# Splitting of the Q and K projections into bf16 parts: the middle part moved from GpSimd to ScalarE, and the parts buffer doubled

A Trainium2 kernel in raw Bass, reviewed for correctness before it was run.

## The reference

~~~python
import numpy as np
import jax
import jax.numpy as jnp
def _softmax(x, axis=-1):
    return jax.nn.softmax(x, axis=axis)
def _gelu(x):
    return jax.nn.gelu(x, approximate=True)
def _silu(x):
    return jax.nn.silu(x)
def _sigmoid(x):
    return jax.nn.sigmoid(x)
def _layernorm(x, axis=-1, eps=1e-05):
    m = jnp.mean(x, axis=axis, keepdims=True)
    v = jnp.var(x, axis=axis, keepdims=True)
    return (x - m) / jnp.sqrt(v + eps)
def _scatter_add(tgt, idx, src, axis=0):
    return tgt.at[idx].add(src)
def _segment_sum(src, seg, n):
    return jax.ops.segment_sum(src, seg, n)
kernel_name = 'mk_macaron_d1_jaxref_r8_251d3d'
def setup_inputs(seed: int=0):
    np.random.seed(seed)
    _w = jnp.asarray
    def _L0_attn_setup():
        import jax, jax.numpy as jnp
        import numpy as np
        B, T, C, H = (2, 256, 128, 16)
        R = 32
        LORA_SCALE = 0.5
        HD = C // H
        def lora_linear(x, w, b, la, lb):
            return x @ w.T + b + LORA_SCALE * (x @ la.T @ lb.T)
        key = jax.random.key(seed)
        ks = jax.random.split(key, 8)
        std = 0.02
        return {'x': jax.random.normal(ks[0], (B, T, C), jnp.float32), 'w_attn': jax.random.normal(ks[1], (3 * C, C), jnp.float32) * std, 'b_attn': jnp.zeros((3 * C,), jnp.float32), 'la_attn': jax.random.normal(ks[2], (R, C), jnp.float32) * std, 'lb_attn': jax.random.normal(ks[3], (3 * C, R), jnp.float32) * std, 'w_proj': jax.random.normal(ks[4], (C, C), jnp.float32) * std, 'b_proj': jnp.zeros((C,), jnp.float32), 'la_proj': jax.random.normal(ks[5], (R, C), jnp.float32) * std, 'lb_proj': jax.random.normal(ks[6], (C, R), jnp.float32) * std}
    _L0_attn_in = _L0_attn_setup()
    def _L0_ffn_setup():
        import jax, jax.numpy as jnp
        import numpy as np
        NUM_EXPERTS = 8
        IN_FEATURES = 128
        HIDDEN_FEATURES = 512
        GATE_DIM = 16
        EPS = 0.0001
        key = jax.random.key(seed)
        ks = jax.random.split(key, 7)
        hidden_states = jax.random.normal(ks[0], (1, 256, IN_FEATURES), dtype=jnp.float32)
        wg_red = jax.random.normal(ks[1], (GATE_DIM, IN_FEATURES), dtype=jnp.float32) * 0.02
        wg = jax.random.normal(ks[2], (NUM_EXPERTS, GATE_DIM), dtype=jnp.float32)
        w1 = jax.random.uniform(ks[3], (NUM_EXPERTS, IN_FEATURES, HIDDEN_FEATURES), dtype=jnp.float32)
        b1 = jax.random.uniform(ks[4], (NUM_EXPERTS, HIDDEN_FEATURES), dtype=jnp.float32)
        w2 = jax.random.uniform(ks[5], (NUM_EXPERTS, HIDDEN_FEATURES, IN_FEATURES), dtype=jnp.float32)
        b2 = jax.random.uniform(ks[6], (NUM_EXPERTS, IN_FEATURES), dtype=jnp.float32)
        return {'hidden_states': hidden_states, 'wg_red': wg_red, 'wg': wg, 'w1': w1, 'b1': b1, 'w2': w2, 'b2': b2}
    _L0_ffn_in = _L0_ffn_setup()
    _d = {'L0_attn_x': _L0_attn_in['x'], 'L0_attn_w_attn': _L0_attn_in['w_attn'], 'L0_attn_b_attn': _L0_attn_in['b_attn'], 'L0_attn_la_attn': _L0_attn_in['la_attn'], 'L0_attn_lb_attn': _L0_attn_in['lb_attn'], 'L0_attn_w_proj': _L0_attn_in['w_proj'], 'L0_attn_b_proj': _L0_attn_in['b_proj'], 'L0_attn_la_proj': _L0_attn_in['la_proj'], 'L0_attn_lb_proj': _L0_attn_in['lb_proj'], 'L0_ffn_wg_red': _L0_ffn_in['wg_red'], 'L0_ffn_wg': _L0_ffn_in['wg'], 'L0_ffn_w1': _L0_ffn_in['w1'], 'L0_ffn_b1': _L0_ffn_in['b1'], 'L0_ffn_w2': _L0_ffn_in['w2'], 'L0_ffn_b2': _L0_ffn_in['b2']}
    _x0 = _d['L0_attn_x']
    _d['L0_attn_x'] = jax.random.normal(jax.random.fold_in(jax.random.key(seed), 1), (4, 1024, 128), dtype=_x0.dtype)
    del _x0
    return _d
def reference(L0_attn_x, L0_attn_w_attn, L0_attn_b_attn, L0_attn_la_attn, L0_attn_lb_attn, L0_attn_w_proj, L0_attn_b_proj, L0_attn_la_proj, L0_attn_lb_proj, L0_ffn_wg_red, L0_ffn_wg, L0_ffn_w1, L0_ffn_b1, L0_ffn_w2, L0_ffn_b2):
    def _L0_attn_ref(x, w_attn, b_attn, la_attn, lb_attn, w_proj, b_proj, la_proj, lb_proj):
        import jax, jax.numpy as jnp
        import numpy as np
        B, T, C, H = (2, 256, 128, 16)
        R = 32
        LORA_SCALE = 0.5
        HD = C // H
        def lora_linear(x, w, b, la, lb):
            return x @ w.T + b + LORA_SCALE * (x @ la.T @ lb.T)
        Bsz, Tlen, Cdim = x.shape
        qkv = lora_linear(x, w_attn, b_attn, la_attn, lb_attn)
        q, k, v = jnp.split(qkv, 3, axis=2)
        rs = lambda t: t.reshape(Bsz, Tlen, H, HD).transpose(0, 2, 1, 3)
        q, k, v = (rs(q), rs(k), rs(v))
        att = jnp.einsum('bhqd,bhkd->bhqk', q, k) * (1.0 / np.sqrt(HD))
        causal = jnp.tril(jnp.ones((Tlen, Tlen), dtype=bool))
        att = jnp.where(causal[None, None], att, -jnp.inf)
        att = jax.nn.softmax(att, axis=-1)
        y = jnp.einsum('bhqk,bhkd->bhqd', att, v)
        y = y.transpose(0, 2, 1, 3).reshape(Bsz, Tlen, Cdim)
        return lora_linear(y, w_proj, b_proj, la_proj, lb_proj)
    def _L0_ffn_ref(hidden_states, wg_red, wg, w1, b1, w2, b2):
        import jax, jax.numpy as jnp
        import numpy as np
        NUM_EXPERTS = 8
        IN_FEATURES = 128
        HIDDEN_FEATURES = 512
        GATE_DIM = 16
        EPS = 0.0001
        b, t, c = hidden_states.shape
        x = hidden_states.reshape(-1, c)
        xr = x @ wg_red.T
        wg_unit = wg / jnp.maximum(jnp.linalg.norm(wg, axis=1, keepdims=True), EPS)
        logits = xr @ wg_unit.T
        gates = jax.nn.softmax(logits, axis=1)
        indices_s = jnp.argmax(gates, axis=1)
        scores = jnp.max(gates, axis=1)
        E = wg.shape[0]
        out = jnp.zeros_like(x)
        for e in range(E):
            mask = (indices_s == e).astype(x.dtype)[:, None]
            h = jax.nn.gelu(x @ w1[e] + b1[e], approximate=False)
            out = out + mask * (h @ w2[e] + b2[e])
        out = out * scores[:, None]
        return out.reshape(b, t, c)
    x = L0_attn_x
    x = x + 0.5 * _L0_ffn_ref(_layernorm(x, axis=-1), L0_ffn_wg_red, L0_ffn_wg, L0_ffn_w1, L0_ffn_b1, L0_ffn_w2, L0_ffn_b2)
    x = x + _L0_attn_ref(_layernorm(x, axis=-1), L0_attn_w_attn, L0_attn_b_attn, L0_attn_la_attn, L0_attn_lb_attn, L0_attn_w_proj, L0_attn_b_proj, L0_attn_la_proj, L0_attn_lb_proj)
    x = x + 0.5 * _L0_ffn_ref(_layernorm(x, axis=-1), L0_ffn_wg_red, L0_ffn_wg, L0_ffn_w1, L0_ffn_b1, L0_ffn_w2, L0_ffn_b2)
    return x
_drawn_inputs = setup_inputs
def setup_inputs(seed=0):
    import zlib
    import numpy as np
    out = dict(_drawn_inputs(seed))
    spreads = {'L0_attn_b_attn': (0.0, 0.8), 'L0_attn_b_proj': (0.0, 1.657)}
    factors = {'L0_attn_w_attn': 8.0,
     'L0_attn_la_attn': 8.0,
     'L0_attn_lb_attn': 8.0,
     'L0_attn_w_proj': 8.0,
     'L0_attn_la_proj': 8.0,
     'L0_attn_lb_proj': 8.0,
     'L0_ffn_b1': 4.024,
     'L0_ffn_b2': 22.454}
    for name, (base, spread) in spreads.items():
        noise = np.random.default_rng([zlib.crc32(name.encode()), seed]).standard_normal(out[name].shape)
        drawn = base * np.exp(spread * noise) if base else spread * noise
        out[name] = jnp.asarray(drawn.astype(out[name].dtype))
    for name, factor in factors.items():
        out[name] = (out[name] * factor).astype(out[name].dtype)
    return out
~~~

## The kernel before

This version passed the check below.

Parts that the change does not touch are left out, as marked.

~~~python
from contextlib import ExitStack
import concourse.bass as bass
from concourse import mybir
P = 128
ALU = mybir.AluOpType
ACT = mybir.ActivationFunctionType
F32 = mybir.dt.float32
BF16 = mybir.dt.bfloat16
I32 = mybir.dt.int32
U32 = mybir.dt.uint32
AX_X = mybir.AxisListType.X
LN_EPS = 1e-5
NORM_EPS = 1e-4
LORA_SCALE = 0.5
BRANCH = 0.5
STAGE = 3
LOWEST = -3.0e38
HEADS = 16
G4 = 4
DMA = 16
Q_PARTS = (0, 0, 0, 1, 1, 1, 2)
K_PARTS = (0, 1, 2, 0, 1, 2, 0)
STACK_RUNS = 3
def macaron_kernel(nc, x, w_attn, b_attn, la_attn, lb_attn, w_proj, b_proj, la_proj, lb_proj,
                   wg_red, wg, w1, b1, w2, b2, out):
    B, T, C = x.shape
    N = B * T
    NT = N // P
    NG = NT // G4
    E, _, F = w1.shape
    FK = F // P
    GD = wg.shape[1]
    R = la_attn.shape[0]
    NS = NT + E - 1
    HD = C // HEADS
    SCALE = float(HD) ** -0.5
    QUADS = HEADS // 4
    QT = T // P
    CW = 512
    NCH = T // CW
    DIAG = CW // P
    SR = len(Q_PARTS) * HD
    KR = SR + 3
    STEPS = [(c, j) for c in range(NCH) for j in range(DIAG * (c + 1))]
    NSTEP = len(STEPS)
    CHUNKS = [(i, kc, pr, hh) for i in range(QT) for kc in range(i // DIAG + 1) for pr in range(2) for hh in range(2)]
    NP1 = len(CHUNKS)
    MAX_PER = NP1 // NSTEP
    MAX_LEAD = 6
    MAX_ITEMS = NP1 + 1
    NQ = B * QUADS
    PRING = 3
    assert C == P and NP1 % NSTEP == 0 and NSTEP % PRING == 0 and NT % 8 == 0
    assert NP1 % (N // CW - NCH) == 0 and MAX_PER == 4 and MAX_LEAD % 2 == 0 and DIAG % 2 == 0
    def diag(t):
        c, j = STEPS[t]
        return j >= DIAG * c
    def width(t):
        c, j = STEPS[t]
        return CW - P * max(0, j - DIAG * c)
    NDIAG = sum(diag(t) for t in range(NSTEP))
    with ExitStack() as ctx:
        def sb(name, shape, dt):
            return ctx.enter_context(nc.sbuf_tensor(name, shape, dt))
        def sem(name):
            return ctx.enter_context(nc.semaphore(name))
        def dram(name, shape, dt):
            return nc.dram_tensor(name, shape, dt, kind="Internal").ap()
        ps = ctx.enter_context(nc.psum_tensor("ps", [P, 8, 512], F32))
        x_sb = sb("x_sb", [P, NT, C], F32)
        z_sb = sb("z_sb", [P, NT, C], F32)
        zT = sb("zT", [P, N], F32)
        w1_sb = sb("w1_sb", [P, E, F], F32)
        w2_sb = sb("w2_sb", [P, E, FK, C], F32)
        b1_rows = sb("b1_rows", [P, E * F], BF16)
        b2_rows = sb("b2_rows", [P, E * C], BF16)
        w_all = sb("w_all", [P, 4 * C], F32)
        wgate = sb("wgate", [P, E], F32)
        b_qkv = sb("b_qkv", [P, 3], F32)
        bv_all = sb("bv_all", [P, C], F32)
        bp_all = sb("bp_all", [P, C], F32)
        ident = sb("ident", [P, P], F32)
        ones_bf = sb("ones_bf", [P, P], BF16)
        before = sb("before", [P, P], BF16)
        causal = sb("causal", [P, 512], F32)
        rev = sb("rev", [P, E], F32)
        minus_half = sb("minus_half", [P, NT], F32)
        starts = sb("starts", [1, NS], F32)
        stats = sb("stats", [P, NT, 6], F32)
        lnw = sb("lnw", [P, 6, NT], F32)
        mean = sb("mean", [P, NT], F32)
        rstd = sb("rstd", [P, NT], F32)
        logit = sb("logit", [P, NT, E], F32)
        gtmp = sb("gtmp", [P, NT, E], F32)
        slot_of = sb("slot_of", [P, NT, E], F32)
        gexp = sb("gexp", [P, NT, E], F32)
        gmax = sb("gmax", [P, 3, NT], F32)
        score = sb("score", [P, NT], F32)
        onehot = sb("onehot", [P, NT, E], BF16)
        scanA = sb("scanA", [P, NT // 2 + NT, E], F32)
        scanB = sb("scanB", [P, NT // 2 + NT, E], F32)
        cnt_i = sb("cnt_i", [P, 2, E], I32)
        padA = sb("padA", [P, E // 2 + E], F32)
        padB = sb("padB", [P, E // 2 + E], F32)
        ebase = sb("ebase", [P, E], F32)
        pos_f = sb("pos_f", [P, NT], F32)
        pos = sb("pos", [P, NT], I32)
        ecmp = sb("ecmp", [1, NS, E - 1], F32)
        etab_f = sb("etab_f", [1, NS], F32)
        etab = sb("etab", [1, NS], I32)
        AW = 2 * (4 * 2 * T // 2) + 4 * QT * P + PRING * 4 * CW
        arena = sb("arena", [P, AW], F32)
        def carve(at, words):
            assert at + words <= AW
            return arena[:, at:at + words], at + words
        gath, at = carve(0, NT * C)
        xin, at = carve(at, 4 * C)
        xs, at = carve(at, 2 * P)
        hid, at = carve(at, 2 * F)
        hT, at = carve(at, 2 * F)
        yr, at = carve(at, 4 * C)
        gath = gath.rearrange("p (a c) -> p a c", a=NT)
        xin = xin.rearrange("p (r c) -> p r c", r=4)
        xs = xs.rearrange("p (r c) -> p r c", r=2)
        hid = hid.rearrange("p (r c) -> p r c", r=2)
        hT = hT.rearrange("p (r k c) -> p r k c", r=2, k=FK)
        yr = yr.rearrange("p (r c) -> p r c", r=4)
        q_stk, at = carve(0, 4 * 2 * T // 2)
        k_stk, at = carve(at, 4 * 2 * T // 2)
        v_aug, at = carve(at, 4 * QT * P)
        prob, _ = carve(at, PRING * 4 * CW)
        vf, at = carve(at, 2 * CW)
        rf, at = carve(at, 2 * CW)
        parts, at = carve(at, 3 * CW)
        q_stk = q_stk.bitcast(BF16).rearrange("p (s r t) -> p s r t", s=4, r=2)
        k_stk = k_stk.bitcast(BF16).rearrange("p (s r t) -> p s r t", s=4, r=2)
        v_aug = v_aug.rearrange("p (s j h d) -> p s j h d", s=4, j=QT, h=4)
        prob = prob.rearrange("p (s g h n) -> p s g h n", s=PRING, g=2, h=2)
        vf = vf.rearrange("p (r n) -> p r n", r=2)
        rf = rf.rearrange("p (r n) -> p r n", r=2)
        parts = parts.bitcast(BF16).rearrange("p (r s n) -> p r s n", r=2, s=3)
        v_all = sb("v_all", [P, NT, C], F32)
        yraw = sb("yraw", [P, NCH, CW], F32)
        rden = sb("rden", [P, NCH, DIAG, 4], F32)
        junk = sb("junk", [P, 2, 512], BF16)
        mx = sb("mx", [P, 2, 4, QT], F32)
        mx0 = sb("mx0", [P, 4, QT], F32)
        nm = sb("nm", [4 * QT, 3, P], F32)
        nm_parts = sb("nm_parts", [4 * QT, 3, P], BF16)
        wattn_in, at = carve(at, 3 * C)
        la_in, at = carve(at, C)
        lb_in, at = carve(at, 3 * R)
        wproj_in, at = carve(at, C)
        lap_in, at = carve(at, C)
        lbp_in, at = carve(at, R)
        lbT, at = carve(at, 4 * C)
        wattn_in = wattn_in.rearrange("p (j c) -> p j c", j=3)
        lb_in = lb_in.rearrange("p (j r) -> p j r", j=3)
        la_in, lap_in, lbT = la_in[0:R], lap_in[0:R], lbT[0:R]
        wgred_in = sb("wgred_in", [GD, C], F32)
        wg_in = sb("wg_in", [E, GD], F32)
        wg_sq = sb("wg_sq", [E, GD], F32)
        wg_n = sb("wg_n", [E, 3], F32)
        wg_unit = sb("wg_unit", [E, GD], F32)
        wgT = sb("wgT", [GD, E], F32)
        BF_W = E * (F + C) // P
        bias_in = sb("bias_in", [P, BF_W], F32)
        bias_r = sb("bias_r", [P, 2, BF_W], F32)
        bias_parts = sb("bias_parts", [P, 3, BF_W], BF16)
        slots = dram("slots", [NS * P, C], F32)
        yslots = dram("yslots", [NS * P, C], F32)
        bias_d = dram("bias_d", [3, E * (F + C)], BF16)
        stack_d = dram("stack_d", [2, HEADS, SR, N], BF16)
        nm_d = dram("nm_d", [3, 4 * QT, P], BF16)
        x_dram = x.rearrange("b t c -> (b t) c").rearrange("(a p) c -> p a c", p=P)
        out_dram = out.rearrange("b t c -> (b t) c").rearrange("(a p) c -> p a c", p=P)
        BW1 = E * F // P
        block = ctx.enter_context(nc.Block())
        TILE_STEPS = NS + 3
        FIRST = 8
        LAST = FIRST + 4 * ((NS - FIRST) // 4)
        def tile_steps(eng, step):
            for s in range(FIRST):
                step(s, s % 4, s // 4)
            with eng.Fori(FIRST // 4, LAST // 4) as turn:
                for r in range(4):
                    step(turn * 4 + r, r, turn)
            for s in range(LAST, TILE_STEPS):
                step(s, s % 4, s // 4)
        def runs(s, lag):
            return not isinstance(s, int) or 0 <= s - lag < NS
        def later(s, lag):
            return not isinstance(s, int) or s - lag >= 0
        def per_ring(r):
            return (NS - r + 3) // 4
# ... lines 196 to 199 left out
        CONSTS = 16
# ... lines 201 to 214 left out
        SMALL_LOADS = 9
        wt_put, wt_got = sem("wt_put"), sem("wt_got")
        qk_put, v32_got, hi_got, rest_got, mid_got, parts_done = (
            sem(n) for n in ("qk_put", "v32_got", "hi_got", "rest_got", "mid_got", "parts_done"))
        qk_out = [sem("q_out"), sem("k_out")]
        v_mul, v_got, k_ones, v_ones = sem("v_mul"), sem("v_got"), sem("k_ones"), sem("v_ones")
        stack_in = [sem(f"stack_in{s}") for s in range(4)]
        quad_free, vaug_in = sem("quad_free"), sem("vaug_in")
        max_mul, max_free, max_done = sem("max_mul"), sem("max_free"), sem("max_done")
        nm_pool, nm_done, nm_out, nm_in = sem("nm_pool"), sem("nm_done"), sem("nm_out"), sem("nm_in")
        score_mul = [sem("score_mulA"), sem("score_mulB")]
        exp_done = [sem("exp_doneA"), sem("exp_doneB")]
        causal_done, prob_free, sums_got, turned, rden_done = (
            sem(n) for n in ("causal_done", "prob_free", "sums_got", "turned", "rden_done"))
        pv_free = [sem(f"pv_free{c}") for c in range(NCH)]
        y_ready, yt_put, yt_got, proj_mul, proj_sum, att_added = (
            sem(n) for n in ("y_ready", "yt_put", "yt_got", "proj_mul", "proj_sum", "att_added"))
        passed, passed_pool = sem("passed"), sem("passed_pool")
        OUT_RUN = STACK_RUNS * DMA
        NQK = N // CW
        def quads(eng, quad):
            with eng.Fori(0, B - 1) as b:
                for r in range(QUADS):
                    quad(b, r, b * QUADS + r)
            for r in range(QUADS):
                quad(B - 1, r, (B - 1) * QUADS + r)
        BATCH_STEPS = QUADS * NSTEP
        def score_steps(eng, step, head, tail):
            def at(b, g):
                q, t = divmod(g, NSTEP)
                step(b, q, b * QUADS + q, t)
            for g in range(head):
                at(0, g)
            with eng.Fori(0, B - 1) as b:
                for g in range(head, head + BATCH_STEPS):
                    at(b, g)
            for g in range(head, BATCH_STEPS + tail):
                at(B - 1, g)
        def real(u):
            return not isinstance(u, int) or 0 <= u < NQ
        def max_chunks(t):
            n = MAX_PER * (t + MAX_LEAD)
            ahead, n = (1, n) if n < NP1 else (2, n - NP1)
            return ahead, range(n, n + MAX_PER)
        def first(u):
            return isinstance(u, int) and u == 0
        def chunk_item(u, n):
            return n if first(u) else u * MAX_ITEMS + (n - 1 + (n >= MAX_PER))
        def turn_item(u):
            return (u + 1) * MAX_ITEMS + (MAX_PER - 1 if real(u + 1) else -1)
        def chunk_bank(u, r, n):
            return 5 + (n if first(u) else r * MAX_ITEMS + n - 1 + (n >= MAX_PER)) % 2
        def turn_bank(u, r):
            return 5 + ((r + 1) * MAX_ITEMS + (MAX_PER if real(u + 1) else 0) - 1) % 2
        PV_BANK = (4, 7)
        def attention_sp(sp):
            rows = stack_d.rearrange("w h (d k) n -> w (h d) k n", d=HD)
            def store(n):
                for w in range(2):
                    sp.wait_ge(parts_done, n * 2 + (w + 1))
                    cols = slice(n * CW, (n + 1) * CW)
                    for k0, blocks, src in (((0, 3, parts[:, w, 0:1, :].broadcast_to([P, 3, CW])),
                                             (3, 3, parts[:, w, 1:2, :].broadcast_to([P, 3, CW])),
                                             (6, 1, parts[:, w, 2:3, :])),
                                            ((0, 3, parts[:, w, :, :]), (3, 3, parts[:, w, :, :]), (6, 1, parts[:, w, 0:1, :])))[w]:
                        sp.dma_start(rows[w, :, k0:k0 + blocks, cols], src).then_inc(qk_out[w], DMA)
            def load_stack(b, r, u):
                sp.wait_ge(quad_free, u + 1)
                for w, stk in ((0, q_stk), (1, k_stk)):
                    for half in range(2):
                        src = stack_d[w, 4 * r + half:4 * r + half + 3:2, :, bass.ds(b * T, T)].rearrange("h s t -> s h t")
                        sp.dma_start(stk[64 * half:64 * half + SR, r, :, :], src).then_inc(stack_in[r], DMA)
            def pass_maxima(r, u):
                sp.wait_ge(nm_done, u + 1)
                if not isinstance(u, int) or u > 0:
                    sp.wait_ge(nm_in, u * 2 * DMA)
                sp.dma_start(nm_d.rearrange("s m q -> m s q"), nm_parts[:]).then_inc(nm_out, DMA)
                sp.wait_ge(nm_out, (u + 1) * DMA)
                rows = nm_d.rearrange("s (g h i) q -> h s g (i q)", g=2, h=2)
                for half in range(2):
                    sp.dma_start(q_stk[64 * half + SR:64 * half + KR, r, :, :], rows[half]).then_inc(nm_in, DMA)
            for n in range(NCH):
                store(n)
            for w in range(2):
                sp.wait_ge(qk_out[w], NCH * OUT_RUN)
            sp.wait_ge(k_ones, 1)
            load_stack(0, 0, 0)
            load_stack(0, 1, 1)
            for n in range(NCH, NQK):
                store(n)
            for w in range(2):
                sp.wait_ge(qk_out[w], NQK * OUT_RUN)
            pass_maxima(0, 0)
            def quad(b, r, u):
                if real(u + 2):
                    load_stack(b + (r + 2) // QUADS, (r + 2) % QUADS, u + 2)
                if real(u + 1):
                    pass_maxima((r + 1) % QUADS, u + 1)
            quads(sp, quad)
        def attention_pool(pool):
            pool.wait_ge(moe_added, NT)
            pool.memset(k_stk[:], 1.0).then_inc(k_ones, 1)
            pool.memset(v_aug[:], 1.0).then_inc(v_ones, 1)
            for n in range(NQK):
                for w in range(2):
                    pool.wait_ge(rest_got, n * 2 + (w + 1))
                    if n > 0:
                        pool.wait_ge(qk_out[w], n * OUT_RUN)
                    pool.tensor_copy(parts[:, w, 1, :], rf[:, w, :]).then_inc(mid_got, 1)
            pool.wait_ge(v_got, NG)
            pool.wait_ge(v_ones, 1)
            def values(b, r, u):
                pool.wait_ge(quad_free, u + 1)
                pool.sem_inc(passed_pool, 1)
                pool.tensor_copy(v_aug[:, r, :, :, 0:HD],
                                 v_all[:, bass.ds(b * QT, QT), r * 4 * HD:(r + 1) * 4 * HD].rearrange("p j (h d) -> p j h d", h=4)).then_inc(vaug_in, 1)
            values(0, 0, 0)
            def split_maxima(u):
                pool.wait_ge(max_free, turn_item(u) + 3)
                if not first(u):
                    pool.wait_ge(nm_out, u * DMA)
                pool.sem_inc(passed_pool, 1)
                pool.tensor_copy(nm_parts[:, 0, :], nm[:, 0, :]).then_inc(nm_pool, 1)
                pool.wait_ge(nm_pool, u * 3 + 1)
                pool.tensor_tensor(nm[:, 1, :], nm[:, 0, :], nm_parts[:, 0, :], ALU.subtract).then_inc(nm_pool, 1)
                pool.wait_ge(nm_pool, u * 3 + 2)
                pool.sem_inc(passed_pool, 1)
                pool.tensor_copy(nm_parts[:, 1, :], nm[:, 1, :]).then_inc(nm_pool, 1)
                pool.wait_ge(nm_pool, u * 3 + 3)
                pool.tensor_tensor(nm_parts[:, 2, :], nm[:, 1, :], nm_parts[:, 1, :], ALU.subtract).then_inc(nm_done, 1)
            split_maxima(0)
            def quad(b, r, u):
                if real(u + 1):
                    values(b + (r + 1) // QUADS, (r + 1) % QUADS, u + 1)
                for t in range(NSTEP):
                    if t == NSTEP - MAX_LEAD and real(u + 1):
                        split_maxima(u + 1)
                    if diag(t):
                        for g in range(2):
                            pool.wait_ge(exp_done[g], u * NSTEP + (t + 1))
                            pool.sem_inc(passed_pool, 1)
                            tri = prob[:, t % PRING, g, :, 0:P]
                            pool.affine_select(out=tri, in_=tri, compare_op=ALU.is_ge, fill=0.0, base=0,
                                               pattern=[[0, 2], [1, P]], channel_multiplier=-1).then_inc(causal_done, 1)
            quads(pool, quad)
        def attention_act(act):
            act.wait_ge(small_in, SMALL_LOADS * DMA)
            for n in range(NQK):
                for w in range(2):
                    act.wait_ge(qk_put, n * 2 + (w + 1))
                    if n > 0:
                        act.wait_ge(parts_done, n * 2 + (w - 1))
                        act.wait_ge(qk_out[w], n * OUT_RUN)
                    act.activation(vf[:, w, :], ps[:, 2 + w, :], ACT.Identity, bias=b_qkv[:, w:w + 1]).then_inc(v32_got, 1)
                    act.wait_ge(v32_got, n * 2 + (w + 1))
                    act.copy(parts[:, w, 0, :], vf[:, w, :]).then_inc(hi_got, 1)
            for w in range(2):
                act.wait_ge(qk_out[w], NQK * OUT_RUN)
            def take_sums(u, c):
                act.wait_ge(prob_free, u * NSTEP + (PRING + (DIAG, NSTEP)[c]))
                act.copy(yraw[:, c, :], ps[:, PV_BANK[c], :]).then_inc(sums_got, 1)
            def step(b, q, u, t):
                n = width(t)
                if real(u):
                    for g in range(2):
                        act.wait_ge(score_mul[g], u * NSTEP + (t + 1))
                        act.wait_ge(prob_free, u * NSTEP + (t + 1))
                        act.activation(prob[:, t % PRING, g, :, 0:n], ps[:, 2 * g:2 * g + 2, 0:n], ACT.Exp,
                                       scale=SCALE).then_inc(exp_done[g], 1)
                if t == 0 and real(u - 1):
                    take_sums(u - 1, 1)
                if t == DIAG and real(u):
                    take_sums(u, 0)
            score_steps(act, step, 2, 2)
            for g in range(NG):
                act.wait_ge(yt_put, g + 1)
                act.copy(zT[:, g * 512:(g + 1) * 512], ps[:, g % 2, :]).then_inc(yt_got, 1)
        def prepare_attention(v, put, own):
            v.wait_ge(wt_put, 1)
            put(v.tensor_copy(w_all[:], ps[:, 6, :]))
            v.tensor_copy(lbT[:], ps[0:R, 7, :]).then_inc(wt_got, 1)
            v.wait_ge(wt_put, 2)
            own()
            v.scalar_tensor_tensor(out=w_all[:], in0=ps[:, 6, :], scalar=LORA_SCALE, in1=w_all[:],
                                   op0=ALU.mult, op1=ALU.add).then_inc(wt_got, 1)
        def attention_dve(v, moments):
            for g in range(NG):
                v.wait_ge(v_mul, g + 1)
                v.tensor_tensor(v_all[:, G4 * g:G4 * (g + 1), :], ps[:, 4 + g % 2, :].rearrange("p (a c) -> p a c", a=G4),
                                bv_all[:].unsqueeze(1).broadcast_to([P, G4, C]), ALU.add).then_inc(v_got, 1)
            def qk_rest(n):
                for w in range(2):
                    v.wait_ge(hi_got, n * 2 + (w + 1))
                    v.tensor_tensor(rf[:, w, :], vf[:, w, :], parts[:, w, 0, :], ALU.subtract).then_inc(rest_got, 1)
            def qk_low(n):
                for w in range(2):
                    v.wait_ge(mid_got, n * 2 + (w + 1))
                    v.tensor_tensor(parts[:, w, 2, :], rf[:, w, :], parts[:, w, 1, :], ALU.subtract).then_inc(parts_done, 1)
            def maxima(u, r, chunks):
                for n in chunks:
                    i, kc, pr, hh = CHUNKS[n]
                    keys = min(512, (i + 1) * P - kc * 512)
                    item = chunk_item(u, n)
                    v.wait_ge(max_mul, item + 1)
                    bank = ps[:, chunk_bank(u, r, n), 0:keys]
                    h = 2 * pr + hh
                    if kc == i // DIAG:
                        v.wait_ge(max_free, item + 1)
                        v.sem_inc(passed, 1)
                        v.tensor_tensor_reduce(out=junk[:, n % 2, 0:keys], in0=bank, in1=causal[:, 512 - keys:512], scale=1.0,
                                               scalar=LOWEST, op0=ALU.add, op1=ALU.max,
                                               accum_out=mx[:, r % 2, h, i:i + 1]).then_inc(max_free, 1)
                    else:
                        v.tensor_reduce(mx0[:, h, i:i + 1], bank, AX_X, ALU.max).then_inc(max_free, 1)
            def join_maxima(u, r):
                v.wait_ge(max_free, chunk_item(u, NP1 - 1) + 3)
                both = mx[:, r % 2, :, DIAG:]
                v.tensor_tensor(both, both, mx0[:, :, DIAG:], ALU.max).then_inc(max_done, 1)
            def negate_maxima(u, r):
                if not first(u):
                    v.wait_ge(nm_done, u)
                v.wait_ge(max_mul, turn_item(u) + 1)
                v.tensor_scalar(nm[:, 0, :], ps[0:4 * QT, turn_bank(u, r), 0:P], -1.0, None, ALU.mult).then_inc(max_free, 1)
            def divide(b, q, u, c):
                r = q % QUADS
                v.wait_ge(turned, u * NCH + (c + 1))
                sums = ps[:, PV_BANK[c], :].rearrange("p (a h d) -> p a h d", a=DIAG, h=4)
                v.reciprocal(rden[:, c], sums[:, :, :, HD]).then_inc(rden_done, 1)
                v.wait_ge(rden_done, u * NCH + (c + 1))
                t0 = (b + (q - r) // QUADS) * QT + DIAG * c
                v.tensor_tensor(z_sb[:, bass.ds(t0, DIAG), r * 4 * HD:(r + 1) * 4 * HD].rearrange("p a (h d) -> p a h d", h=4),
                                sums[:, :, :, 0:HD], rden[:, c].unsqueeze(3).broadcast_to([P, DIAG, 4, HD]), ALU.mult).then_inc(pv_free[c], 1)
            for n in range(NCH):
                qk_rest(n)
                qk_low(n)
            per = NP1 // (NQK - NCH)
            for n in range(NCH, NQK):
                qk_rest(n)
                at = (n - NCH) * per
                maxima(0, 0, range(at, at + per // 2))
                qk_low(n)
                maxima(0, 0, range(at + per // 2, at + per))
            join_maxima(0, 0)
            maxima(1, 1, range(MAX_PER))
            negate_maxima(0, 0)
            maxima(1, 1, range(MAX_PER, MAX_PER * MAX_LEAD))
            def step(b, q, u, t):
                ahead, chunks = max_chunks(t)
                if real(u + ahead):
                    maxima(u + ahead, (q + ahead) % QUADS, chunks)
                if t == NSTEP - MAX_LEAD - 1 and real(u + 1):
                    join_maxima(u + 1, (q + 1) % QUADS)
# ... lines 467 to 473 left out
            for g in range(NG):
# ... lines 475 to 477 left out
                v.wait_ge(proj_sum, g + 1)
                v.tensor_tensor(xg, xg, bp_all[:].unsqueeze(1).broadcast_to([P, G4, C]), ALU.add).then_inc(att_added, 1)
                if g % 2:
                    v.wait_ge(att_added, g + 1)
# ... lines 482 to 493 left out
        def attention_pe(pe):
# ... lines 495 to 497 left out
            for c in range(NCH):
                pe.sem_inc(pv_free[c], 1)
            pe.sem_inc(prob_free, PRING)
            pe.wait_ge(zt_got, 2 * NG)
            for g in range(NG):
# ... lines 503 to 508 left out
            def project(n):
                for w in range(2):
                    if n > 0:
                        pe.wait_ge(v32_got, n * 2 + (w - 1))
                    pe.matmul(ps[:, 2 + w, :], w_all[:, w * C:(w + 1) * C], zT[:, n * CW:(n + 1) * CW], start=True, stop=True).then_inc(qk_put, 1)
            def max_scores(u, r, chunks):
                for n in chunks:
# ... lines 516 to 521 left out
            def turn_maxima(u, r):
                pe.wait_ge(max_done, u + 1)
                pe.wait_ge(max_free, turn_item(u) + 1)
                pe.transpose(ps[0:4 * QT, turn_bank(u, r), 0:P], mx[:, r % 2, :, :].rearrange("p h i -> p (h i)"),
                             ident[:]).then_inc(max_mul, 1)
            def scores(u, r, t, g):
# ... lines 528 to 533 left out
                for hh in range(2):
                    rows = slice(64 * hh, 64 * hh + KR)
                    mm = pe.matmul(ps[:, 2 * g + hh, 0:n], k_stk[rows, r, g, j * P:(j + 1) * P],
                                   q_stk[rows, r, g, (c + 1) * CW - n:(c + 1) * CW], start=True, stop=True)
                mm.then_inc(score_mul[g], 1)
            def weigh(u, r, t):
# ... lines 540 to 550 left out
                for h in range(4):
                    mm = pe.matmul(ps[32 * h:32 * h + 32, PV_BANK[c], CW - n:CW], v_aug[:, r, j, h, :],
                                   prob[:, t % PRING, h // 2, h % 2, 0:n], start=(j == 0), stop=(j == DIAG * (c + 1) - 1))
                mm.then_inc(prob_free, 1)
            def turn_out(u, c):
# ... lines 556 to 560 left out
                mm.then_inc(turned, 1)
            per = NP1 // (NQK - NCH)
            for n in range(NQK):
                project(n)
                if n == NCH:
                    pe.wait_ge(v_got, NG)
                    pe.wait_ge(stack_in[0], 4 * DMA)
                if n >= NCH:
                    max_scores(0, 0, range((n - NCH) * per, (n - NCH + 1) * per))
            pe.wait_ge(v32_got, 2 * NQK)
            pe.wait_ge(stack_in[1], 4 * DMA)
            max_scores(1, 1, range(MAX_PER))
# ... lines 573 to 632 left out
        def take_transposes(act, n):
            for g in range(NG):
                act.wait_ge(zt_put, NG * n + g + 1)
                act.copy(zT[:, g * 512:(g + 1) * 512], ps[:, g % 2, :]).then_inc(zt_got, 1)
        @block.sync
        def _(sp):
# ... lines 639 to 645 left out
            sp.wait_ge(zeros_done, 1)
            sp.dma_start(slots.rearrange("(j p) c -> p j c", p=P), gath[:, 0:1, :].broadcast_to([P, NS, C])).then_inc(slots_clear, DMA)
            sp.dma_start(w1_sb[:], w1.rearrange("e c f -> c e f")).then_inc(w1_in, DMA)
            sp.dma_start(w2_sb[:], w2.rearrange("e (k p) c -> p e k c", p=P)).then_inc(w2_in, DMA)
# ... lines 650 to 663 left out
            with nc.allow_non_contiguous_dma(reason="three bias values per partition"):
                sp.dma_start(b_qkv[:], b_attn.rearrange("(j p) -> p j", p=P)).then_inc(small_in, DMA)
            sp.dma_start(bv_all[:], b_attn[2 * C:].rearrange("(o c) -> o c", o=1).broadcast_to([P, C])).then_inc(small_in, DMA)
            sp.dma_start(bp_all[:], b_proj.rearrange("(o c) -> o c", o=1).broadcast_to([P, C])).then_inc(small_in, DMA)
            def moe(f):
                def step(s, r, turn):
# ... lines 670 to 740 left out
        def _(v):
# ... lines 742 to 751 left out
            def prepare():
# ... lines 753 to 758 left out
                own()
                put(v.tensor_tensor(bias_r[:, 0, :], bias_in[:], bias_parts[:, 0, :], ALU.subtract))
                own()
                put(v.tensor_copy(bias_parts[:, 1, :], bias_r[:, 0, :]))
                own()
                v.tensor_tensor(bias_parts[:, 2, :], bias_r[:, 0, :], bias_parts[:, 1, :], ALU.subtract).then_inc(bias_split, 1)
                v.wait_ge(wprep_pe, 1)
                v.tensor_copy(wgT[:], ps[0:GD, 2, 0:E]).then_inc(wprep_got, 1)
# ... lines 767 to 772 left out
            def layer_norm(n):
                v.wait_ge(bn_done, 4 * (n + 1))
                me, mo, qe, qo = (stats[:, :, k] for k in (1, 4, 2, 5))
                put(v.tensor_tensor(lnw[:, 0, :], me, mo, ALU.add))
                put(v.tensor_tensor(lnw[:, 1, :], me, mo, ALU.subtract))
                put(v.tensor_tensor(lnw[:, 2, :], qe, qo, ALU.add))
                own()
# ... lines 780 to 786 left out
                with v.Fori(0, NG) as g:
                    for a in range(G4):
                        t = g * G4 + a
                        last = v.tensor_scalar(z_sb[:, bass.ds(t, 1), :].rearrange("p a c -> p (a c)"),
                                               x_sb[:, bass.ds(t, 1), :].rearrange("p a c -> p (a c)"),
                                               mean[:, bass.ds(t, 1)], rstd[:, bass.ds(t, 1)], ALU.subtract, ALU.mult)
                    last.then_inc(z_ready, 1)
            def over_e(t):
                return t.unsqueeze(2).broadcast_to([P, NT, E])
            def route(f):
                v.wait_ge(logits_done, f + 1)
# ... lines 798 to 800 left out
                own()
                v.tensor_tensor(gtmp[:], logit[:], over_e(gmax[:, 0, :]), ALU.subtract).then_inc(gate_sub, 1)
                put(v.tensor_tensor(logit[:], logit[:], over_e(gmax[:, 0, :]), ALU.is_equal))
                own()
                put(v.tensor_tensor(logit[:], logit[:], rev[:].unsqueeze(1).broadcast_to([P, NT, E]), ALU.mult))
                own()
                put(v.tensor_reduce(gmax[:, 1, :], logit[:], AX_X, ALU.max))
# ... lines 808 to 816 left out
                H = NT // 2
# ... lines 818 to 820 left out
                own()
                src, dst, d = scanA, scanB, 1
                while d < NT:
                    put(v.tensor_tensor(dst[:, H:, :], src[:, H:, :], src[:, H - d:H + NT - d, :], ALU.add))
                    own()
                    src, dst, d = dst, src, 2 * d
                put(v.tensor_scalar(cnt_i[:, 0, :], src[:, H + NT - 1, :], float(P - 1), None, ALU.add))
                own()
                SH = P.bit_length() - 1
# ... lines 830 to 840 left out
                put(v.tensor_tensor(ebase[:], ebase[:], ends, ALU.add))
                put(v.tensor_tensor(slot_of[:], src[:, H:, :], tot, ALU.subtract))
                own()
                put(v.tensor_tensor(slot_of[:], slot_of[:], front, ALU.add))
                own()
                put(v.tensor_tensor(slot_of[:], slot_of[:], ebase[:].unsqueeze(1).broadcast_to([P, NT, E]), ALU.add))
                own()
                put(v.tensor_tensor(slot_of[:], slot_of[:], onehot[:], ALU.mult))
# ... lines 849 to 851 left out
                v.tensor_copy(pos[:], pos_f[:]).then_inc(pos_done, 1)
                put(v.tensor_tensor(ecmp[:], starts[:].unsqueeze(2).broadcast_to([1, NS, E - 1]),
                                    ends[0:1, 0:E - 1].unsqueeze(1).broadcast_to([1, NS, E - 1]), ALU.is_ge))
                own()
                put(v.tensor_reduce(etab_f[:], ecmp[:], AX_X, ALU.add))
# ... lines 857 to 899 left out
        def _(act):
# ... lines 901 to 903 left out
            def experts(f):
                base = f * NS
                def step(s, r, turn):
# ... lines 907 to 911 left out
                    if runs(s, 3):
# ... lines 913 to 915 left out
                        if not isinstance(full, int) or full > 0:
                            act.wait_ge(y_out[q], (full + f * per_ring(q)) * DMA)
                        act.copy(yr[:, q, :], ps[:, 6 + (r - 3) % 2, 0:C]).then_inc(y_got, 1)
                        act.wait_ge(y_got, s + (base - 2))
                        act.dma_start(yslots[bass.ds((s - 3) * P, P), :], yr[:, q, :]).then_inc(y_out[q], DMA)
# ... lines 921 to 1006 left out
_INS = ['L0_attn_x', 'L0_attn_w_attn', 'L0_attn_b_attn', 'L0_attn_la_attn', 'L0_attn_lb_attn', 'L0_attn_w_proj',
        'L0_attn_b_proj', 'L0_attn_la_proj', 'L0_attn_lb_proj', 'L0_ffn_wg_red', 'L0_ffn_wg', 'L0_ffn_w1',
        'L0_ffn_b1', 'L0_ffn_w2', 'L0_ffn_b2']
def kernel(**inputs):
# ... lines 1011 to 1016 left out
    for name in _INS:
        a = _np.ascontiguousarray(inputs[name])
        arrays[f"in_{name}_dram"] = a
        args.append(nc.dram_tensor(f"in_{name}_dram", a.shape, _mybir.dt.from_np(a.dtype), kind="ExternalInput").ap())
    shape = inputs["L0_attn_x"].shape
    args.append(nc.dram_tensor("out_0_dram", shape, _mybir.dt.float32, kind="ExternalOutput").ap())
# ... lines 1023 to 1026 left out
~~~

## The change

The Q and K projections are split into three bf16 parts and stored to DRAM for the stacked score matmuls. This version gives `parts` two buffers, chosen by `n % 2`, so that chunk `n` can be split while the stores of chunk `n-1` still run. It also takes the middle-part copy off GpSimd and puts it on ScalarE, after both high parts of the chunk. ScalarE now waits only for the subtraction that frees `vf`, and for the stores of two chunks back before it reuses a buffer.

~~~diff
--- before.py
+++ after.py
@@ -107,9 +107,9 @@
         pos = sb("pos", [P, NT], I32)
         ecmp = sb("ecmp", [1, NS, E - 1], F32)
         etab_f = sb("etab_f", [1, NS], F32)
         etab = sb("etab", [1, NS], I32)
-        AW = 2 * (4 * 2 * T // 2) + 4 * QT * P + PRING * 4 * CW
+        AW = 2 * (4 * 2 * T // 2) + 4 * QT * P + PRING * 4 * CW + 384
         arena = sb("arena", [P, AW], F32)
         def carve(at, words):
             assert at + words <= AW
             return arena[:, at:at + words], at + words
@@ -130,16 +130,16 @@
         v_aug, at = carve(at, 4 * QT * P)
         prob, _ = carve(at, PRING * 4 * CW)
         vf, at = carve(at, 2 * CW)
         rf, at = carve(at, 2 * CW)
-        parts, at = carve(at, 3 * CW)
+        parts, at = carve(at, 2 * 3 * CW)
         q_stk = q_stk.bitcast(BF16).rearrange("p (s r t) -> p s r t", s=4, r=2)
         k_stk = k_stk.bitcast(BF16).rearrange("p (s r t) -> p s r t", s=4, r=2)
         v_aug = v_aug.rearrange("p (s j h d) -> p s j h d", s=4, j=QT, h=4)
         prob = prob.rearrange("p (s g h n) -> p s g h n", s=PRING, g=2, h=2)
         vf = vf.rearrange("p (r n) -> p r n", r=2)
         rf = rf.rearrange("p (r n) -> p r n", r=2)
-        parts = parts.bitcast(BF16).rearrange("p (r s n) -> p r s n", r=2, s=3)
+        parts = parts.bitcast(BF16).rearrange("p (b r s n) -> p b r s n", b=2, r=2, s=3)
         v_all = sb("v_all", [P, NT, C], F32)
         yraw = sb("yraw", [P, NCH, CW], F32)
         rden = sb("rden", [P, NCH, DIAG, 4], F32)
         junk = sb("junk", [P, 2, 512], BF16)
@@ -272,12 +272,12 @@
             def store(n):
                 for w in range(2):
                     sp.wait_ge(parts_done, n * 2 + (w + 1))
                     cols = slice(n * CW, (n + 1) * CW)
-                    for k0, blocks, src in (((0, 3, parts[:, w, 0:1, :].broadcast_to([P, 3, CW])),
-                                             (3, 3, parts[:, w, 1:2, :].broadcast_to([P, 3, CW])),
-                                             (6, 1, parts[:, w, 2:3, :])),
-                                            ((0, 3, parts[:, w, :, :]), (3, 3, parts[:, w, :, :]), (6, 1, parts[:, w, 0:1, :])))[w]:
+                    for k0, blocks, src in (((0, 3, parts[:, n % 2, w, 0:1, :].broadcast_to([P, 3, CW])),
+                                             (3, 3, parts[:, n % 2, w, 1:2, :].broadcast_to([P, 3, CW])),
+                                             (6, 1, parts[:, n % 2, w, 2:3, :])),
+                                            ((0, 3, parts[:, n % 2, w, :, :]), (3, 3, parts[:, n % 2, w, :, :]), (6, 1, parts[:, n % 2, w, 0:1, :])))[w]:
                         sp.dma_start(rows[w, :, k0:k0 + blocks, cols], src).then_inc(qk_out[w], DMA)
             def load_stack(b, r, u):
                 sp.wait_ge(quad_free, u + 1)
                 for w, stk in ((0, q_stk), (1, k_stk)):
@@ -314,14 +314,8 @@
         def attention_pool(pool):
             pool.wait_ge(moe_added, NT)
             pool.memset(k_stk[:], 1.0).then_inc(k_ones, 1)
             pool.memset(v_aug[:], 1.0).then_inc(v_ones, 1)
-            for n in range(NQK):
-                for w in range(2):
-                    pool.wait_ge(rest_got, n * 2 + (w + 1))
-                    if n > 0:
-                        pool.wait_ge(qk_out[w], n * OUT_RUN)
-                    pool.tensor_copy(parts[:, w, 1, :], rf[:, w, :]).then_inc(mid_got, 1)
             pool.wait_ge(v_got, NG)
             pool.wait_ge(v_ones, 1)
             def values(b, r, u):
                 pool.wait_ge(quad_free, u + 1)
@@ -362,13 +356,17 @@
             for n in range(NQK):
                 for w in range(2):
                     act.wait_ge(qk_put, n * 2 + (w + 1))
                     if n > 0:
-                        act.wait_ge(parts_done, n * 2 + (w - 1))
-                        act.wait_ge(qk_out[w], n * OUT_RUN)
+                        act.wait_ge(rest_got, n * 2 + (w - 1))
                     act.activation(vf[:, w, :], ps[:, 2 + w, :], ACT.Identity, bias=b_qkv[:, w:w + 1]).then_inc(v32_got, 1)
                     act.wait_ge(v32_got, n * 2 + (w + 1))
-                    act.copy(parts[:, w, 0, :], vf[:, w, :]).then_inc(hi_got, 1)
+                    if n > 1:
+                        act.wait_ge(qk_out[w], (n - 1) * OUT_RUN)
+                    act.copy(parts[:, n % 2, w, 0, :], vf[:, w, :]).then_inc(hi_got, 1)
+                for w in range(2):
+                    act.wait_ge(rest_got, n * 2 + (w + 1))
+                    act.copy(parts[:, n % 2, w, 1, :], rf[:, w, :]).then_inc(mid_got, 1)
             for w in range(2):
                 act.wait_ge(qk_out[w], NQK * OUT_RUN)
             def take_sums(u, c):
                 act.wait_ge(prob_free, u * NSTEP + (PRING + (DIAG, NSTEP)[c]))
@@ -404,13 +402,13 @@
                                 bv_all[:].unsqueeze(1).broadcast_to([P, G4, C]), ALU.add).then_inc(v_got, 1)
             def qk_rest(n):
                 for w in range(2):
                     v.wait_ge(hi_got, n * 2 + (w + 1))
-                    v.tensor_tensor(rf[:, w, :], vf[:, w, :], parts[:, w, 0, :], ALU.subtract).then_inc(rest_got, 1)
+                    v.tensor_tensor(rf[:, w, :], vf[:, w, :], parts[:, n % 2, w, 0, :], ALU.subtract).then_inc(rest_got, 1)
             def qk_low(n):
                 for w in range(2):
                     v.wait_ge(mid_got, n * 2 + (w + 1))
-                    v.tensor_tensor(parts[:, w, 2, :], rf[:, w, :], parts[:, w, 1, :], ALU.subtract).then_inc(parts_done, 1)
+                    v.tensor_tensor(parts[:, n % 2, w, 2, :], rf[:, w, :], parts[:, n % 2, w, 1, :], ALU.subtract).then_inc(parts_done, 1)
             def maxima(u, r, chunks):
                 for n in chunks:
                     i, kc, pr, hh = CHUNKS[n]
                     keys = min(512, (i + 1) * P - kc * 512)
~~~

## The check

The check is the build for the chip, then a run in the instruction-level simulator with its race detector on. The run must end, and the outputs must be finite and agree with the reference within bounds. The ways it can end:

A. it passes
B. a data race: two accesses to the same memory (SBUF, PSUM or DRAM) that nothing orders, a PSUM bank conflict among them
C. a semaphore race: a wait that different increments can meet, or an increment or clear that is not ordered with a wait and can change what the wait sees
D. deadlock or hang: instructions wait on each other for ever, whether the build finds the cycle, the simulator stops, or the run times out
E. NaN or inf turns up in an output or on the way
F. wrong values: finite, but they differ from the reference by more than the check allows
G. a read of memory that was never written or still holds another tile's data, or an access out of bounds
H. the build refuses the kernel: no space, an operand or instruction that the hardware rules do not allow, or a check of the builder such as low-precision accumulation
I. the chip stops the program with an error

## The review, before the run

Sizes: N = 4096, CW = 512, NQK = 8, NCH = 2, OUT_RUN = 3·16 = 48, NP1 = 48.

**Arena.** `vf` is 12288..13312, `rf` ..14336 and `parts` ..17408 (3072 words = 6144 bf16 = 2·2·3·512). The weight staging follows and `lbT` ends at 18816. AW = 18432 + 384 = 18816, so the carve fits exactly. `prob` still overlaps the staging. ScalarE writes `prob` only after `score_mul`, which PE raises after its weight preparation, and after `qk_out` reaches 8·48. Safe.

**SBUF total.** The declared tensors sum to about 212,576 bytes per partition. The Trainium skill's SBUF page gives about 208 KiB usable, or 212,992. It fits by a few hundred bytes, with some risk from padding.

**vf.** ScalarE rewrites `vf[:, w, :]` after `act.wait_ge(rest_got, n * 2 + (w - 1))`. That is exactly the count after the subtraction of (n-1, w). Safe.

**rf.** DVE writes it and ScalarE reads it after `rest_got >= 2n+w+1`. DVE's `qk_low` waits for `mid_got`, so the next `qk_rest` follows both readers. The remaining DVE write-after-read is in program order, a form `route` already uses on `logit`.

**parts between engines.** High, middle and low parts are chained through `hi_got`, `rest_got`, `mid_got` and `parts_done`, with 16 increments each and matching waits. Safe.

**Deadlock.** ScalarE's middle copies need only `rest_got(n)`, which DVE raises before its maxima. The PE bank waits are unchanged, and `stack_in[0]` needs only stores 0 and 1. No cycle.

**GpSimd.** Without its loop it reaches `values` and `split_maxima` sooner. Both keep their own waits (`v_got`, `v_ones`, `quad_free`, `max_free`).

**PSUM.** Banks 2 and 3 are still protected by `v32_got` in `project`.

**Numerics.** The same fp32-to-bf16 copy runs on another engine, and ScalarE already makes the high part.

**parts against the stores: least trust.** ScalarE reuses a buffer after

`if n > 1: act.wait_ge(qk_out[w], (n - 1) * OUT_RUN)`

This is meant to say that store n-2 has landed. However, `qk_out[w]` is one semaphore for both buffers, and `store` waits only for `parts_done`, never for an earlier store.

In the old code the high copy waited for `n * OUT_RUN`. Store n could therefore not be issued until stores 0..n-1 were complete, and at most one run of three DMAs was in flight per semaphore. That order is gone.

- At n = 2, ScalarE waits for `qk_out[0] >= 48`. Store 0 (three DMAs) and store 1 (three DMAs) may both be in flight. ScalarE's middle copies of chunk 1 let DVE finish `parts_done`, and SP then issues store 1 while ScalarE goes on to chunk 2.
- The count 48 can be 32 from store 0 plus 16 from store 1, or a mixture of partial engine increments. ScalarE may then overwrite `parts[:, 0, 0, 0, :]` while a store-0 DMA still reads it.
- n = 3 is saved because SP waits for 96 before it goes on to store 2.
- n = 4 waits for 144 with stores 2 and 3 both possible, and n = 5 waits for 192 with stores 3 and 4. The same holds to the end.

The DMA page of the Trainium skill says that completion is not first-in-first-out on one issuing engine. It calls for one semaphore per in-flight slot, not one per stream. The kernel follows that rule elsewhere (`y_out[q]`, `stack_in[r]`). Here nothing closes the doubt: the wait can be met by different increments. A detector could instead report the resulting overlap on `parts` as a data race.

Chances: A 10%, B 13%, C 67%, D 2%, E 1%, F 1%, G 1%, H 5%, I 0%.

Forecast: C

## The result

The version failed with a data race.

~~~text
RaceCondition: Single-core race (core 0)
WRITE(arena) without proper synchronization with prior op READ(arena) which is DVE instruction #309, but this WRITE is only synchronized with DVE instructions through #308.
Prior Instruction I-2113 : DVE TensorTensor wait:S[mid_got]>=1 out=[dt.bfloat16@arena_set+29696:[[37632, 128], [1, 512]]] in=[dt.float32@arena_set+13312:[[18816, 128], [1, 512]], dt.bfloat16@arena_set+29184:[[37632, 128], [1, 512]]] op=AluOpType.subtract  update:S[parts_done]++1
Current Instruction I-2117 : DVE TensorTensor wait:S[hi_got]>=3 out=[dt.float32@arena_set+13312:[[18816, 128], [1, 512]]] in=[dt.float32@arena_set+12288:[[18816, 128], [1, 512]], dt.bfloat16@arena_set+31744:[[37632, 128], [1, 512]]] op=AluOpType.subtract  update:S[rest_got]++1
~~~

## The repair

A later version passed the same check. Against the failing version:

~~~diff
--- before.py
+++ after.py
@@ -210,19 +210,19 @@
         xt_put, xt_got, up_done, gelu_done, ht_put, ht_got, down_done, y_got = (
             sem(n) for n in ("xt_put", "xt_got", "up_done", "gelu_done", "ht_put", "ht_got", "down_done", "y_got"))
         y_out = [sem(f"y_out{r}") for r in range(4)]
         gathered = [sem(f"gathered{g}") for g in range(4)]
         moe_added, out_done = sem("moe_added"), sem("out_done")
         SMALL_LOADS = 9
         wt_put, wt_got = sem("wt_put"), sem("wt_got")
         qk_put, v32_got, hi_got, rest_got, mid_got, parts_done = (
             sem(n) for n in ("qk_put", "v32_got", "hi_got", "rest_got", "mid_got", "parts_done"))
-        qk_out = [sem("q_out"), sem("k_out")]
+        qk_out = [[sem(f"q_out{b}"), sem(f"k_out{b}")] for b in range(2)]
         v_mul, v_got, k_ones, v_ones = sem("v_mul"), sem("v_got"), sem("k_ones"), sem("v_ones")
         stack_in = [sem(f"stack_in{s}") for s in range(4)]
         quad_free, vaug_in = sem("quad_free"), sem("vaug_in")
         max_mul, max_free, max_done = sem("max_mul"), sem("max_free"), sem("max_done")
         nm_pool, nm_done, nm_out, nm_in = sem("nm_pool"), sem("nm_done"), sem("nm_out"), sem("nm_in")
         score_mul = [sem("score_mulA"), sem("score_mulB")]
         exp_done = [sem("exp_doneA"), sem("exp_doneB")]
         causal_done, prob_free, sums_got, turned, rden_done = (
             sem(n) for n in ("causal_done", "prob_free", "sums_got", "turned", "rden_done"))
@@ -261,55 +261,57 @@
         def chunk_item(u, n):
             return n if first(u) else u * MAX_ITEMS + (n - 1 + (n >= MAX_PER))
         def turn_item(u):
             return (u + 1) * MAX_ITEMS + (MAX_PER - 1 if real(u + 1) else -1)
         def chunk_bank(u, r, n):
             return 5 + (n if first(u) else r * MAX_ITEMS + n - 1 + (n >= MAX_PER)) % 2
         def turn_bank(u, r):
             return 5 + ((r + 1) * MAX_ITEMS + (MAX_PER if real(u + 1) else 0) - 1) % 2
         PV_BANK = (4, 7)
+        def stored(eng, n):
+            for b in range(2):
+                for w in range(2):
+                    eng.wait_ge(qk_out[b][w], n // 2 * OUT_RUN)
         def attention_sp(sp):
             rows = stack_d.rearrange("w h (d k) n -> w (h d) k n", d=HD)
             def store(n):
                 for w in range(2):
                     sp.wait_ge(parts_done, n * 2 + (w + 1))
                     cols = slice(n * CW, (n + 1) * CW)
                     for k0, blocks, src in (((0, 3, parts[:, n % 2, w, 0:1, :].broadcast_to([P, 3, CW])),
                                              (3, 3, parts[:, n % 2, w, 1:2, :].broadcast_to([P, 3, CW])),
                                              (6, 1, parts[:, n % 2, w, 2:3, :])),
                                             ((0, 3, parts[:, n % 2, w, :, :]), (3, 3, parts[:, n % 2, w, :, :]), (6, 1, parts[:, n % 2, w, 0:1, :])))[w]:
-                        sp.dma_start(rows[w, :, k0:k0 + blocks, cols], src).then_inc(qk_out[w], DMA)
+                        sp.dma_start(rows[w, :, k0:k0 + blocks, cols], src).then_inc(qk_out[n % 2][w], DMA)
             def load_stack(b, r, u):
                 sp.wait_ge(quad_free, u + 1)
                 for w, stk in ((0, q_stk), (1, k_stk)):
                     for half in range(2):
                         src = stack_d[w, 4 * r + half:4 * r + half + 3:2, :, bass.ds(b * T, T)].rearrange("h s t -> s h t")
                         sp.dma_start(stk[64 * half:64 * half + SR, r, :, :], src).then_inc(stack_in[r], DMA)
             def pass_maxima(r, u):
                 sp.wait_ge(nm_done, u + 1)
                 if not isinstance(u, int) or u > 0:
                     sp.wait_ge(nm_in, u * 2 * DMA)
                 sp.dma_start(nm_d.rearrange("s m q -> m s q"), nm_parts[:]).then_inc(nm_out, DMA)
                 sp.wait_ge(nm_out, (u + 1) * DMA)
                 rows = nm_d.rearrange("s (g h i) q -> h s g (i q)", g=2, h=2)
                 for half in range(2):
                     sp.dma_start(q_stk[64 * half + SR:64 * half + KR, r, :, :], rows[half]).then_inc(nm_in, DMA)
             for n in range(NCH):
                 store(n)
-            for w in range(2):
-                sp.wait_ge(qk_out[w], NCH * OUT_RUN)
+            stored(sp, NCH)
             sp.wait_ge(k_ones, 1)
             load_stack(0, 0, 0)
             load_stack(0, 1, 1)
             for n in range(NCH, NQK):
                 store(n)
-            for w in range(2):
-                sp.wait_ge(qk_out[w], NQK * OUT_RUN)
+            stored(sp, NQK)
             pass_maxima(0, 0)
             def quad(b, r, u):
                 if real(u + 2):
                     load_stack(b + (r + 2) // QUADS, (r + 2) % QUADS, u + 2)
                 if real(u + 1):
                     pass_maxima((r + 1) % QUADS, u + 1)
             quads(sp, quad)
         def attention_pool(pool):
             pool.wait_ge(moe_added, NT)
@@ -355,25 +357,24 @@
             act.wait_ge(small_in, SMALL_LOADS * DMA)
             for n in range(NQK):
                 for w in range(2):
                     act.wait_ge(qk_put, n * 2 + (w + 1))
                     if n > 0:
                         act.wait_ge(rest_got, n * 2 + (w - 1))
                     act.activation(vf[:, w, :], ps[:, 2 + w, :], ACT.Identity, bias=b_qkv[:, w:w + 1]).then_inc(v32_got, 1)
                     act.wait_ge(v32_got, n * 2 + (w + 1))
                     if n > 1:
-                        act.wait_ge(qk_out[w], (n - 1) * OUT_RUN)
+                        act.wait_ge(qk_out[n % 2][w], n // 2 * OUT_RUN)
                     act.copy(parts[:, n % 2, w, 0, :], vf[:, w, :]).then_inc(hi_got, 1)
                 for w in range(2):
                     act.wait_ge(rest_got, n * 2 + (w + 1))
                     act.copy(parts[:, n % 2, w, 1, :], rf[:, w, :]).then_inc(mid_got, 1)
-            for w in range(2):
-                act.wait_ge(qk_out[w], NQK * OUT_RUN)
+            stored(act, NQK)
             def take_sums(u, c):
                 act.wait_ge(prob_free, u * NSTEP + (PRING + (DIAG, NSTEP)[c]))
                 act.copy(yraw[:, c, :], ps[:, PV_BANK[c], :]).then_inc(sums_got, 1)
             def step(b, q, u, t):
                 n = width(t)
                 if real(u):
                     for g in range(2):
                         act.wait_ge(score_mul[g], u * NSTEP + (t + 1))
                         act.wait_ge(prob_free, u * NSTEP + (t + 1))
@@ -397,18 +398,20 @@
                                    op0=ALU.mult, op1=ALU.add).then_inc(wt_got, 1)
         def attention_dve(v, moments):
             for g in range(NG):
                 v.wait_ge(v_mul, g + 1)
                 v.tensor_tensor(v_all[:, G4 * g:G4 * (g + 1), :], ps[:, 4 + g % 2, :].rearrange("p (a c) -> p a c", a=G4),
                                 bv_all[:].unsqueeze(1).broadcast_to([P, G4, C]), ALU.add).then_inc(v_got, 1)
             def qk_rest(n):
                 for w in range(2):
                     v.wait_ge(hi_got, n * 2 + (w + 1))
+                    if n > 0:
+                        v.wait_ge(parts_done, n * 2 + (w - 1))
                     v.tensor_tensor(rf[:, w, :], vf[:, w, :], parts[:, n % 2, w, 0, :], ALU.subtract).then_inc(rest_got, 1)
             def qk_low(n):
                 for w in range(2):
                     v.wait_ge(mid_got, n * 2 + (w + 1))
                     v.tensor_tensor(parts[:, n % 2, w, 2, :], rf[:, w, :], parts[:, n % 2, w, 1, :], ALU.subtract).then_inc(parts_done, 1)
             def maxima(u, r, chunks):
                 for n in chunks:
                     i, kc, pr, hh = CHUNKS[n]
                     keys = min(512, (i + 1) * P - kc * 512)
~~~

## Which parts matter

Each of these was run through the same check:

- only the part of the repair at lines 270 to 270 (from `def attention_sp(sp):`) of the failing version: failed with a data race, as before

## Why

**The two instructions.** In words, `vf` starts at 12288, `rf` at 13312 and `parts` at 14336, which is bf16 element 28672.

The prior instruction reads 13312 and bf16 29184 and writes bf16 29696. It is `qk_low(0)` with `w = 0`, which reads `rf[:, 0, :]`.

The current instruction waits for `hi_got>=3`, reads bf16 31744 (28672 + 3072, buffer 1) and writes 13312. It is `qk_rest(1)` with `w = 0`, which overwrites `rf[:, 0, :]`. Both run on DVE, so this is a write-after-read hazard within one engine.

**Why nothing orders them.** The checker does not accept program order on DVE here. It asks for a semaphore path.

Before the third `hi_got` increment, ScalarE passes these waits on DVE:
- its middle copies of chunk 0 wait for `rest_got` 1 and 2;
- its bias-add of chunk 1 waits for `rest_got >= 1`.

The strongest is `rest_got >= 2`, which is `qk_rest(0)` with `w = 1`. The next compute instruction in DVE order is `qk_low(0)` with `w = 0`, one step past that point. This matches "synchronized with DVE instructions through #308" against a reader numbered #309.

**What the change took away.** The passing version had ScalarE wait before refilling `vf`:

`act.wait_ge(parts_done, n * 2 + (w - 1))`

For `n = 1`, `w = 0` this is `parts_done >= 1`, the completion of `qk_low(0)` with `w = 0`. Through `hi_got` the order reached `qk_rest(1)`, so that wait guarded both `vf` and `rf`. The removed wait for `n * OUT_RUN` reached the same point, because SP issues store `n-1` only after its own wait on `parts_done`. The new line `act.wait_ge(rest_got, n * 2 + (w - 1))` is the exact count for `vf` and says nothing about the last reader of `rf`. `rf` itself was not doubled.

**What removes it.** In `qk_rest` the repair adds, for `n > 0`,

`v.wait_ge(parts_done, n * 2 + (w - 1))`

Each write of `rf[:, w, :]` then waits for the previous chunk's `qk_low` on the same `w`. That increment comes from an earlier instruction of the same engine, so the wait cannot deadlock. It supplies the order the message asks for, by a real wait on completion. By the code, this wait alone answers the reported message (not run).

**The rest of the repair.** Splitting `qk_out` by buffer, with `stored` and its callers, addresses another fault. One semaphore counted the stores of both `parts` buffers, so a count of 48 at `n = 2` could mix stores 0 and 1. Those lines play no part in the printed message.

That fault also lies later. ScalarE's wait on `qk_out` at `n = 2` comes after its `rest_got >= 3`, and the third `rest_got` increment belongs to the flagged instruction itself.

**What the evidence does not settle.** The one partial run inserted only the definition of `stored` at line 270. Nothing calls it there, so the same failure is expected and says little. No run shows the DVE wait alone, or the semaphore split alone. Whether the check would have rejected the shared `qk_out` is therefore not run. It is also not shown why the checker accepts the neighbouring `logit` operations in `route`.

## On a chip

Nothing shown establishes harm from the reported pair. By the code, `qk_low(0)` with `w = 1` runs between the two, and the Trainium skill's PSUM page calls VectorE's queue strict FIFO; the VectorE page's stale-data measurements are of reads after writes, and one intervening operation removed them, while this hazard is a write after a read. The shared `qk_out` count is different: the skill's DMA page reports stale data when two DMAs in flight share one semaphore, so a ScalarE overwrite under a running store is a plausible harm there (not run).

## The review in hindsight

The forecast was C and the result was B, at a place the review had closed. The step that went wrong is: "The remaining DVE write-after-read is in program order, a form `route` already uses on `logit`." It assumed that program order on DVE satisfies the checker for `rf`, on the strength of one precedent whose acceptance was not explained.

The diff held the warning. The removed wait on `parts_done` ordered `qk_rest(n)` after `qk_low(n-1)` through ScalarE and `hi_got`. The review checked its replacement only for `vf`, and it never asked which other buffer the old wait had covered. Following `hi_got >= 3` back to `rest_got >= 2` would have shown the path ending one instruction short of the `rf` reader. The kernel also waits on DVE's own semaphores elsewhere, as in `v.wait_ge(max_free, item + 1)` before `junk` is reused.

The concern over `qk_out` was sound reasoning, and the repair does split that semaphore. It was not the first failure, and no run isolates it. The remark that a detector might report a data race concerned `parts` against the stores, so it does not count as naming this cause.

## What to carry to other kernels

When a wait is replaced by an earlier one, list every buffer the old wait protected, including those protected only through a third engine, and find a new order for each. Do not count program order on DVE as an order for reuse of a buffer: here the race detector rejected a DVE write after a DVE read that no semaphore path covered. Doubling one buffer of a chain leaves its single-buffered neighbours, such as `rf`, with the old reuse hazard. When stores from two buffers can be in flight together, give each buffer its own DMA semaphore, as the Trainium skill's DMA page advises.
